# A change to a kernel

A Trainium2 kernel in raw Bass. Each change is traced through the code before it is run; then its result is given, and at the end why.

## The inputs

From the reference program:

~~~python
kernel_name = 'mk_dlrm_tower_d1_rec_r8_35d7d6'
~~~

The reference program's inputs, by name, type and shape:

~~~text
r_dense_t: float32 [512, 256]
ids: int32 [512, 26]
tbl_0: float32 [1000, 64]
tbl_1: float32 [1000, 64]
tbl_2: float32 [1000, 64]
tbl_3: float32 [1000, 64]
tbl_4: float32 [125000, 64]
tbl_5: float32 [1250, 64]
tbl_6: float32 [12500, 64]
tbl_7: float32 [12500, 64]
tbl_8: float32 [1250, 64]
tbl_9: float32 [1250, 64]
tbl_10: float32 [1000, 64]
tbl_11: float32 [125000, 64]
tbl_12: float32 [12500, 64]
tbl_13: float32 [1000, 64]
tbl_14: float32 [1250, 64]
tbl_15: float32 [1250, 64]
tbl_16: float32 [1250, 64]
tbl_17: float32 [125000, 64]
tbl_18: float32 [12500, 64]
tbl_19: float32 [1000, 64]
tbl_20: float32 [1250, 64]
tbl_21: float32 [1250, 64]
tbl_22: float32 [12500, 64]
tbl_23: float32 [1000, 64]
tbl_24: float32 [12500, 64]
tbl_25: float32 [12500, 64]
W_top1: float32 [768, 512]
b_top1: float32 [512]
W_top2: float32 [512, 256]
b_top2: float32 [256]
W_top3: float32 [256, 1]
L0_rec_Wd: float32 [128, 256]
L0_rec_gd: float32 [128]
L0_rec_bd: float32 [128]
L0_rec_Ws: float32 [128, 64]
L0_rec_gs: float32 [128]
L0_rec_bs: float32 [128]
L0_rec_Wsi: float32 [32, 26]
L0_rec_gsi: float32 [32]
L0_rec_bsi: float32 [32]
L0_rec_Wl: float32 [512, 528]
L0_rec_gl: float32 [512]
L0_rec_bl: float32 [512]
~~~

## The kernel

This version passes the check below. Parts that the changes do not touch are left out, as marked.

~~~python
from contextlib import ExitStack
import concourse.bass as bass
import numpy as np
from concourse import mybir
P = 128
BATCH, N_SPARSE, D_SPARSE, D_DENSE = 512, 26, 64, 256
E, PROJ, MAXD, DIMS_IN_USE = 128, 32, 512, 384
H1, H2 = 512, 256
EPS = 1e-5
QUARTERS = 4
QB = BATCH // QUARTERS
UNITS = 8
UB = QB // UNITS
TILES = QB * N_SPARSE // P
PERIOD = TILES // 2
BLOCK = 4
GROUPS = QB // BLOCK
CW = PROJ + 2
BT = BLOCK * PROJ
BW = BT + BLOCK + 1
HALVES = 2
HB = UB // BLOCK // HALVES
KD = D_DENSE // P
KZ = DIMS_IN_USE // P
KTOP = KZ + KD
K1, K2 = H1 // P, H2 // P
XROWS = 2 * PROJ + 2
PAIR_TILES = 6
HALFP = PROJ // 2
def chunk_pairs():
    need = [-(-(UB * N_SPARSE * (u + 1)) // (2 * P)) for u in range(UNITS)]
    return [(a, b) for a, b in zip([0] + need[:-1], need)]
# ... lines 33 to 36 left out
        lo, hi = UB * u, UB * (u + 1)
# ... lines 38 to 45 left out
CHUNKS = chunk_pairs()
MIX, MIX_COLS = segments()
def pair_rows():
    rows = []
    for kt in range(PAIR_TILES):
        for k in range(P):
            if kt < 4:
                rows.append((k % PROJ, 4 * kt + k // PROJ))
            else:
                rows.append((HALFP + k % HALFP, HALFP + 8 * (kt - 4) + k // HALFP))
    return rows
def tower(nc, tables, ids, bases, eye, ws, wmix, gs, bs, dense, wd, gd, bd, wl, wlx, gpq, bpq, fold, foldx, xscale,
          w1, b1, w2, b2, w3, gl, bl, out):
    f32, i32 = mybir.dt.float32, mybir.dt.int32
    ALU, ACT, AX = mybir.AluOpType, mybir.ActivationFunctionType, mybir.AxisListType
    scratch = nc.dram_tensor("pairs_scratch", (CW, PROJ, BLOCK, GROUPS), f32, kind="Internal").ap()
    ctx = ExitStack()
    with ctx:
        def sb(name, shape, dt=f32):
            return ctx.enter_context(nc.sbuf_tensor(name, shape, dt))
        def bank(name):
            return ctx.enter_context(nc.psum_tensor(name, [P, 512], f32))
        def sem(name):
            return ctx.enter_context(nc.semaphore(name))
# ... lines 70 to 72 left out
        eye_sb = sb("eye_sb", [P, P])
        emb = sb("emb", [P, TILES, D_SPARSE])
        embT = sb("embT", [P, 2, 2 * P])
        ws_sb = sb("ws_sb", [P, E])
        ws_mean = sb("ws_mean", [P, 1])
        sq1 = sb("sq1", [P, 2, 4, E])
        ss1 = sb("ss1", [P, 2, 4])
        std1 = sb("std1", [P, 2, 4])
        rstd1 = sb("rstd1", [P, 2, 4])
        yn = sb("yn", [P, TILES, E])
        mix_sb = sb("mix_sb", [P, MIX_COLS // PROJ, PROJ])
        mix_mean = sb("mix_mean", [P, MIX_COLS // PROJ])
        gs_sb = sb("gs_sb", [E, 1])
        bs_rep = sb("bs_rep", [N_SPARSE, E])
        shift = sb("shift", [E, PROJ])
# ... lines 88 to 93 left out
        crossed = sb("crossed", [P, BW, GROUPS])
        pairsT = sb("pairsT", [P, PAIR_TILES, QB])
        extraT = sb("extraT", [P, QB])
        dense_sb = sb("dense_sb", [P, KD, BATCH])
        wd_sb = sb("wd_sb", [P, KD, E])
        gd_sb = sb("gd_sb", [E, 1])
        bd_sb = sb("bd_sb", [E, 1])
        xstat = sb("xstat", [P, QUARTERS, 6])
        xmv = sb("xmv", [P, QUARTERS, 2])
        xstd = sb("xstd", [P, QUARTERS])
        xrstd = sb("xrstd", [P, QUARTERS])
        xn = sb("xn", [P, QUARTERS, E])
        xT = sb("xT", [E, QUARTERS, BLOCK, GROUPS])
        sx = sb("sx", [1, BATCH])
        ones = sb("ones", [P, 1])
        eps = sb("eps", [P, 1])
        wl_sb = sb("wl_sb", [P, PAIR_TILES, MAXD])
# ... lines 111 to 133 left out
        h2 = sb("h2", [P, K2, QB])
        y_all = sb("y_all", [1, QUARTERS, QB])
        pT = bank("pT")
        pY = ctx.enter_context(nc.psum_tensor("pY", [P, 2, 4, E], f32))
        pA = [bank("pA0"), bank("pA1")]
        pZ = [bank("pZ0"), bank("pZ1")]
        pW = bank("pW")
        ids_in = sem("ids_in")
        ws_in = sem("ws_in")
        dense_in = sem("dense_in")
        mix_in = sem("mix_in")
# ... lines 145 to 147 left out
        consts_ready = sem("consts_ready")
        ws_steps = sem("ws_steps")
        mix_steps = sem("mix_steps")
        x_projected = sem("x_projected")
        x_stats = sem("x_stats")
        x_std = sem("x_std")
        x_rstd = sem("x_rstd")
        x_normed = sem("x_normed")
        x_transposed = sem("x_transposed")
        x_ready = sem("x_ready")
        shift_made = sem("shift_made")
        shift_ready = sem("shift_ready")
        sx_made = sem("sx_made")
        sx_ready = sem("sx_ready")
# ... lines 162 to 175 left out
        yn_ready = sem("yn_ready")
# ... lines 177 to 183 left out
        t_ready = sem("t_ready")
        cross_done = sem("cross_done")
        cross_copied = sem("cross_copied")
        pairs_out = sem("pairs_out")
        pairs_in = sem("pairs_in")
        linked = sem("linked")
        link_stats = sem("link_stats")
        link_mean = sem("link_mean")
# ... lines 192 to 203 left out
        def after(eng, semaphore, value):
            if not (isinstance(value, int) and value <= 0):
                eng.wait_ge(semaphore, value)
        def quarters(eng, step, last_lag):
            for s in range(UNITS):
                step(0, s)
            with eng.Fori(1, QUARTERS) as i:
                for s in range(UNITS):
                    step(i, s)
            for s in range(last_lag + 1):
                step(QUARTERS, s)
        def unit(i, s, lag):
            q, u = (i, s - lag) if s >= lag else (i - 1, s - lag + UNITS)
            if isinstance(i, int) and (q < 0 or q >= QUARTERS):
                return None
            return q, u
        def quarter_step(i, s, at):
            return s == at and not (isinstance(i, int) and i == 0)
        LAG_Y, LAG_YN, LAG_A, LAG_Y2, LAG_T, LAG_Z = 1, 2, 2, 3, 4, 5
        SLOT_LINK, SLOT_TOP = 6, 7
        block = ctx.enter_context(nc.Block())
        @block.gpsimd
        def _(pool):
# ... lines 227 to 237 left out
        def _(sp):
            sp.dma_start(ids_sb[:, :], ids).then_inc(ids_in, 16)
            sp.dma_start(bases_sb[:, :], bases).then_inc(ids_in, 16)
            sp.dma_start(ws_sb[:, :], ws).then_inc(ws_in, 16)
            sp.dma_start(eye_sb[:, :], eye).then_inc(ws_in, 16)
            sp.dma_start(dense_sb[:, :, :], dense).then_inc(dense_in, 16)
            sp.dma_start(wd_sb[:, :, :], wd).then_inc(dense_in, 16)
            sp.dma_start(gd_sb[:, :], gd).then_inc(dense_in, 16)
            sp.dma_start(bd_sb[:, :], bd).then_inc(dense_in, 16)
            sp.dma_start(mix_sb[:, :, :], wmix).then_inc(mix_in, 16)
            sp.dma_start(gs_sb[:, :], gs).then_inc(mix_in, 16)
            sp.dma_start(bs_rep[:, :], bs.broadcast_to([N_SPARSE, E])).then_inc(mix_in, 16)
            sp.dma_start(wl_sb[:, :, :], wl).then_inc(wl_in, 16)
            sp.dma_start(wlx_sb[:, :], wlx).then_inc(wl_in, 16)
            sp.dma_start(gpq_sb[:, :, :], gpq).then_inc(wl_in, 16)
# ... lines 253 to 260 left out
            sp.dma_start(w3_sb[:, :], w3).then_inc(top_in, 16)
            sp.dma_start(gl_sb[:, :], gl).then_inc(top_in, 16)
            sp.dma_start(bl_sb[:, :], bl).then_inc(top_in, 16)
            sp.wait_ge(sx_ready, 1)
            sp.wait_ge(consts_ready, 1)
            def store_pairs(q):
                sp.wait_ge(cross_copied, HALVES * UNITS * (q + 1))
                for b4 in range(BLOCK):
                    sp.dma_start(scratch[0:PROJ, :, b4, :].rearrange("c p g -> p c g"),
                                 crossed[PROJ * b4:PROJ * (b4 + 1), PROJ * b4:PROJ * (b4 + 1), :]
                                 ).then_inc(pairs_out, 16)
                    sp.dma_start(scratch[PROJ:CW, :, b4, :].rearrange("c p g -> p c g"),
                                 crossed[PROJ * b4:PROJ * (b4 + 1), BT + b4:BW:BLOCK - b4, :]).then_inc(pairs_out, 16)
            def load_pairs(q):
                sp.wait_ge(pairs_out, 32 * BLOCK * (q + 1))
                rows = scratch.rearrange("c p b g -> c p (b g)")
                sp.dma_start(pairsT[:, 0:4, :],
                             rows[0:HALFP].rearrange("(t c) p b -> (c p) t b", t=4)).then_inc(pairs_in, 16)
                for t in range(2):
                    c0 = HALFP + 8 * t
                    sp.dma_start(pairsT[:, 4 + t, :], rows[c0:c0 + 8, HALFP:PROJ, :]).then_inc(pairs_in, 16)
                sp.dma_start(extraT[0:2 * PROJ, :],
                             rows[PROJ:CW].rearrange("c p b -> (c p) b")).then_inc(pairs_in, 16)
                sp.wait_ge(sx_ready, 1)
                sp.dma_start(extraT[2 * PROJ:2 * PROJ + 1, :], sx[0:1, bass.ts(q, QB)]).then_inc(pairs_in, 16)
            store_pairs(0)
            load_pairs(0)
            with sp.Fori(1, QUARTERS) as q:
                sp.wait_ge(pairs_in, 80 * q)
                store_pairs(q)
                sp.wait_ge(sx_ready, 1)
                sp.wait_ge(linked, q)
                load_pairs(q)
            sp.wait_ge(pW_free, QUARTERS + 1)
            sp.dma_start(out, y_all[:, :, :]).then_inc(y_out, 16)
            sp.wait_ge(y_out, 16)
        @block.tensor
        def _(pe):
            def prepare():
                pe.wait_ge(dense_in, 64)
                for t in range(QUARTERS):
                    for k in range(KD):
                        mm = nc.tensor.matmul(pW[:, E * t:E * (t + 1)], dense_sb[:, k, P * t:P * (t + 1)],
                                              wd_sb[:, k, :], start=k == 0, stop=k == KD - 1)
                mm.then_inc(x_projected, 1)
                pe.wait_ge(x_normed, 1)
                pe.wait_ge(ws_in, 32)
                for t in range(QUARTERS):
                    mm = nc.tensor.transpose(pA[0][:, P * t:P * (t + 1)], xn[:, t, :], eye_sb[:, :])
                mm.then_inc(x_transposed, 1)
            def prepare_mix():
                pe.wait_ge(mix_steps, 3)
                nc.tensor.matmul(pW[:, 0:PROJ], bs_rep[:, :], mix_sb[0:N_SPARSE, 0, :],
                                 start=True, stop=True).then_inc(shift_made, 1)
                pe.wait_ge(shift_ready, 1)
                pe.wait_ge(x_ready, 1)
                nc.tensor.matmul(pW[0:1, :], ones[:, :], xT[:, :, :, :].rearrange("e q b g -> e (q b g)"),
                                 start=True, stop=True).then_inc(sx_made, 1)
            def prepare_link():
                pe.wait_ge(fold_ready, 1)
                pe.wait_ge(sx_ready, 1)
                for k in range(PAIR_TILES):
                    nc.tensor.matmul(pW[0:XROWS, :], fold_sb[:, k, :], wl_sb[:, k, :], start=k == 0, stop=False)
                nc.tensor.matmul(pW[0:XROWS, :], foldx_sb[:, :], wlx_sb[:, :],
                                 start=False, stop=True).then_inc(wx_made, 1)
# ... lines 326 to 342 left out
            def stage_y(q, u):
                n = UNITS * q + u
                lo, hi = CHUNKS[u]
                pe.wait_ge(embT_ready, n + 1)
                after(pe, yn_ready, n)
                for j in range(hi - lo):
                    for t in range(2):
                        rows = slice(D_SPARSE * t, D_SPARSE * (t + 1))
                        mm = nc.tensor.matmul(pY[:, t, j, :], embT[rows, u % 2, P * j:P * (j + 1)], ws_sb[rows, :],
                                              start=True, stop=True)
                mm.then_inc(projected, 1)
            def stage_a(q, u):
                n = UNITS * q + u
                pe.wait_ge(yn_ready, n + 1)
                after(pe, y2_ready, n - 1)
                segs = MIX[u % len(MIX)]
                for t, first, count, col in segs:
                    tile = PERIOD * (u // len(MIX)) + t
                    mm = nc.tensor.matmul(
                        pA[u % 2][:, PROJ * first:PROJ * (first + count)], yn[:, tile, :],
                        mix_sb[:, col // PROJ:col // PROJ + count, :].rearrange("p b c -> p (b c)"),
                        start=t == segs[0][0], stop=t == segs[-1][0], skip_group_check=True)
                mm.then_inc(mixed, 1)
            def stage_z(q, u):
                n = UNITS * q + u
                pe.wait_ge(t_ready, n + 1)
                pe.wait_ge(x_placed, n + 1)
                for h in range(HALVES):
                    after(pe, cross_copied, HALVES * (n - 1) + h + 1)
                    for j in range(HB):
                        block_tx = tx[:, u % 2, HB * h + j]
                        mm = nc.tensor.matmul(pZ[h][:, BW * j:BW * (j + 1)], block_tx[:, 0:BT],
                                              block_tx, start=True, stop=True)
                    mm.then_inc(cross_done, 1)
            def link(q):
                pe.wait_ge(pairs_in, 80 * (q + 1))
                pe.wait_ge(pW_free, q + 1)
                for k in range(PAIR_TILES):
                    nc.tensor.matmul(pW[:, :], pairsT[:, k, :], wl_sb[:, k, :], start=k == 0, stop=False)
                nc.tensor.matmul(pW[:, :], extraT[0:XROWS, :], wx[:, :], start=False, stop=True).then_inc(linked, 1)
            def transpose_z(q):
                pe.wait_ge(z_ready, q + 1)
                for k in range(KZ):
                    mm = nc.tensor.transpose(pW[:, P * k:P * (k + 1)], zn[:, P * k:P * (k + 1)], eye_sb[:, :])
                mm.then_inc(z_transposed, 1)
# ... lines 388 to 408 left out
            def step(i, s):
                if quarter_step(i, s, SLOT_TOP):
                    transpose_z(i - 1)
                if (at := unit(i, s, LAG_Z)):
                    stage_z(*at)
                if quarter_step(i, s, SLOT_TOP):
                    top1(i - 1)
                if (at := unit(i, s, 0)):
                    stage_t(*at)
                if quarter_step(i, s, SLOT_LINK):
                    link(i - 1)
                if isinstance(i, int) and i == 0:
                    if s == 1:
                        pe.wait_ge(ws_steps, 3)
                    if s == 2:
                        prepare_mix()
                    if s == 5:
                        prepare_link()
                    if s == 6:
                        prepare_top()
                if (at := unit(i, s, LAG_Y)):
                    stage_y(*at)
                if quarter_step(i, s, SLOT_TOP):
                    top2(i - 1)
                if (at := unit(i, s, LAG_A)):
                    stage_a(*at)
                if quarter_step(i, s, SLOT_TOP):
                    top3(i - 1)
            prepare()
            quarters(pe, step, UNITS - 1)
        @block.scalar
        def _(act):
            act.wait_ge(consts_ready, 1)
            act.wait_ge(x_stats, 2 * QUARTERS)
            act.activation(xstd[:, :], xmv[:, :, 1], ACT.Sqrt, bias=eps[:, :]).then_inc(x_std, 1)
            def make_sx():
                act.wait_ge(sx_made, 1)
                act.activation(sx[:, :], pW[0:1, :], ACT.Copy).then_inc(sx_ready, 1)
            def copy_embT(q, u):
                n = UNITS * q + u
                w = P * (CHUNKS[u][1] - CHUNKS[u][0])
                act.wait_ge(transposed, n + 1)
                after(act, projected, n - 1)
                act.activation(embT[:, u % 2, 0:w], pT[:, 0:w], ACT.Copy).then_inc(embT_ready, 1)
            def square1(q, u):
                n = UNITS * q + u
                w = 2 * (CHUNKS[u][1] - CHUNKS[u][0])
                act.wait_ge(projected, n + 1)
                after(act, std1_ready, n - 1)
                for t in range(w):
                    a = act.activation(sq1[:, u % 2, t, :], pY[:, t % 2, t // 2, :], ACT.Square, accum_out=ss1[:, u % 2, t:t + 1])
                a.then_inc(summed1, 1)
            def root1(q, u):
                n = UNITS * q + u
                w = 2 * (CHUNKS[u][1] - CHUNKS[u][0])
                act.wait_ge(summed1, n + 1)
                after(act, rstd1_ready, n - 1)
                act.activation(std1[:, u % 2, 0:w], ss1[:, u % 2, 0:w], ACT.Sqrt, bias=eps[:, :],
                               scale=1.0 / E).then_inc(std1_ready, 1)
            def square2(q, u):
                n = UNITS * q + u
                act.wait_ge(y2_ready, n + 1)
                after(act, summed2, n - 1)
                act.activation(sq2[:, u % 2], y2[:, u % 2], ACT.Square).then_inc(squared2, 1)
# ... lines 473 to 478 left out
            def copy_cross(q, u):
                n = UNITS * q + u
                for h in range(HALVES):
                    act.wait_ge(cross_done, HALVES * n + h + 1)
                    if u == 0 and h == 0:
                        after(act, pairs_out, 32 * BLOCK * q)
                    g = (UB // BLOCK) * u + HB * h
                    act.activation(crossed[:, :, g:g + HB].rearrange("p c g -> p g c"),
                                   pZ[h][:, 0:HB * BW].rearrange("p (g c) -> p g c", c=BW),
# ... lines 488 to 501 left out
            def relu2(q):
                act.wait_ge(top2_done, q + 1)
                for c in range(K2):
                    a = act.activation(h2[:, c, :], pW[:, QB * c:QB * (c + 1)], ACT.Relu, bias=b2_sb[:, c:c + 1])
                a.then_inc(h2_ready, 1)
            def step(i, s):
                if quarter_step(i, s, SLOT_TOP):
                    copy_hz(i - 1)
                if (at := unit(i, s, LAG_Y)):
                    copy_embT(*at)
                if (at := unit(i, s, LAG_Z)):
                    copy_cross(*at)
                if quarter_step(i, s, SLOT_TOP):
                    relu1(i - 1)
                if (at := unit(i, s, LAG_Y2)):
                    square2(*at)
                if isinstance(i, int) and i == 0 and s == 2:
                    make_sx()
                if quarter_step(i, s, SLOT_TOP):
                    relu2(i - 1)
                if (at := unit(i, s, LAG_Y)):
                    square1(*at)
                    root1(*at)
                if quarter_step(i, s, SLOT_LINK):
                    root_link(i - 1)
                if (at := unit(i, s, LAG_Y2)):
                    root2(*at)
            quarters(act, step, UNITS - 1)
        @block.vector
        def _(dve):
            V = nc.vector
            def prepare():
                V.memset(ones[:, :], 1.0)
                V.memset(tx[:, :, :, BW - 1:BW], 1.0)
                V.memset(extraT[2 * PROJ:3 * PROJ, :], 1.0)
                V.memset(eps[:, :], EPS).then_inc(consts_ready, 1)
                dve.wait_ge(ids_in, 32)
                V.tensor_tensor(rows_sb[:, :], ids_sb[:, :], bases_sb[:, :], ALU.add).then_inc(rows_ready, 1)
                dve.wait_ge(ws_in, 32)
                V.tensor_reduce(ws_mean[:, :], ws_sb[:, :], AX.X, ALU.add).then_inc(ws_steps, 1)
                dve.wait_ge(ws_steps, 1)
                V.tensor_scalar(ws_mean[:, :], ws_mean[:, :], 1.0 / E, None, ALU.mult).then_inc(ws_steps, 1)
                dve.wait_ge(ws_steps, 2)
                V.tensor_scalar(ws_sb[:, :], ws_sb[:, :], ws_mean[:, :], None, ALU.subtract).then_inc(ws_steps, 1)
                dve.wait_ge(x_projected, 1)
                for t in range(QUARTERS):
                    V.bn_stats(xstat[:, t, :], pW[:, E * t:E * (t + 1)]).then_inc(x_stats, 1)
                dve.wait_ge(x_stats, QUARTERS)
                for t in range(QUARTERS):
                    V.bn_aggr(xmv[:, t, :], xstat[:, t, :]).then_inc(x_stats, 1)
                dve.wait_ge(x_std, 1)
                V.reciprocal(xrstd[:, :], xstd[:, :]).then_inc(x_rstd, 1)
                dve.wait_ge(x_rstd, 1)
                dve.wait_ge(x_stats, 2 * QUARTERS)
                for t in range(QUARTERS):
                    v = V.tensor_scalar(xn[:, t, :], pW[:, E * t:E * (t + 1)], xmv[:, t, 0:1], xrstd[:, t:t + 1],
                                        ALU.subtract, ALU.mult)
                v.then_inc(x_normed, 1)
                dve.wait_ge(mix_in, 48)
                V.tensor_reduce(mix_mean[:, :], mix_sb[:, :, :], AX.X, ALU.add).then_inc(mix_steps, 1)
                dve.wait_ge(mix_steps, 1)
                V.tensor_scalar(mix_mean[:, :], mix_mean[:, :], 1.0 / PROJ, None, ALU.mult).then_inc(mix_steps, 1)
                dve.wait_ge(x_transposed, 1)
                dve.wait_ge(dense_in, 64)
                V.tensor_scalar(xT[:, :, :, :].rearrange("e q b g -> e (q b g)"), pA[0][:, :], gd_sb[:, :], bd_sb[:, :],
                                ALU.mult, ALU.add).then_inc(x_ready, 1)
                dve.wait_ge(mix_steps, 2)
                V.tensor_tensor(mix_sb[:, :, :], mix_sb[:, :, :],
                                mix_mean[:, :, None].broadcast_to([P, MIX_COLS // PROJ, PROJ]),
                                ALU.subtract).then_inc(mix_steps, 1)
            def make_shift():
                dve.wait_ge(shift_made, 1)
                V.tensor_copy(shift[:, :], pW[:, 0:PROJ]).then_inc(shift_ready, 1)
            def fold_link():
                dve.wait_ge(wl_in, 112)
                V.tensor_tensor(gg[:, :], gpq_sb[:, 0, :], gpq_sb[:, 1, :], ALU.mult).then_inc(gg_ready, 1)
                V.scalar_tensor_tensor(fold_sb[:, :, XROWS - 1], bpq_sb[:, 0, :], float(E), bpq_sb[:, 1, :],
                                       ALU.mult, ALU.mult).then_inc(fold_ready, 1)
            def scale_link():
                dve.wait_ge(wx_made, 1)
                V.tensor_scalar(wx[:, :], pW[0:XROWS, :], xscale_sb[:, :], None, ALU.mult).then_inc(wx_ready, 1)
                dve.wait_ge(gg_ready, 1)
                for k in range(PAIR_TILES):
                    V.tensor_scalar(wl_sb[:, k, :], wl_sb[:, k, :], gg[:, k:k + 1], None,
                                    ALU.mult).then_inc(wl_ready, 1)
            def scale_top():
                dve.wait_ge(bias1_made, 1)
                dve.wait_ge(top_in, 112)
                V.tensor_tensor(bias1[:, :], pW[:, 0:K1], b1_sb[:, :], ALU.add).then_inc(pW_free, 1)
                for k in range(KZ):
                    V.tensor_scalar(w1_sb[:, k, :], w1_sb[:, k, :], gl_sb[:, k:k + 1], None,
                                    ALU.mult).then_inc(w1_ready, 1)
# ... lines 594 to 599 left out
            def norm1(q, u):
                n = UNITS * q + u
                lo, hi = 2 * CHUNKS[u][0], 2 * CHUNKS[u][1]
                m = (hi - lo) // 2
                dve.wait_ge(rstd1_ready, n + 1)
                after(dve, mixed, n - UNITS + 2)
                V.tensor_tensor(yn[:, lo:hi, :].rearrange("p (j t) e -> p t j e", t=2), pY[:, :, 0:m, :],
                                rstd1[:, u % 2, 0:2 * m].rearrange("p (j t) -> p t j", t=2)[:, :, :, None]
                                .broadcast_to([P, 2, m, E]), ALU.mult).then_inc(yn_ready, 1)
            def affine2(q, u):
                n = UNITS * q + u
                dve.wait_ge(mixed, n + 1)
# ... lines 612 to 639 left out
                                y2[:, u % 2].rearrange("e (g b) c -> e g b c", b=BLOCK),
                                rstd2[:, u % 2].rearrange("e (g b) -> e g b", b=BLOCK)[:, :, :, None]
                                .broadcast_to([E, UB // BLOCK, BLOCK, PROJ]), ALU.mult).then_inc(t_ready, 1)
            def link_norm(q):
                dve.wait_ge(linked, q + 1)
                V.bn_stats(wstat[:, :], pW[:, :]).then_inc(link_stats, 1)
                dve.wait_ge(consts_ready, 1)
# ... lines 647 to 655 left out
                y_q = y_all[:, q, :] if isinstance(q, int) else y_all[:, bass.ds(q, 1), :].rearrange("o q b -> o (q b)")
                V.tensor_scalar(y_q, pW[0:1, 0:QB], 1.0, None, ALU.mult).then_inc(pW_free, 1)
            def step(i, s):
                if isinstance(i, int) and i == 0:
                    if s == 2:
                        make_shift()
                    if s == 5:
                        fold_link()
                        scale_link()
                    if s == 6:
                        scale_top()
                if (at := unit(i, s, LAG_Y2)):
                    affine2(*at)
                if (at := unit(i, s, LAG_YN)):
# ... lines 670 to 676 left out
                    link_norm(i - 1)
                if (at := unit(i, s, LAG_Y2)):
                    sum2(*at)
                if quarter_step(i, s, SLOT_TOP):
                    copy_y(i - 1)
            prepare()
            quarters(dve, step, UNITS - 1)
def kernel(**inputs):
    import concourse.bacc as bacc
    from concourse.bass_utils import run_bass_kernel_spmd
# ... lines 687 to 689 left out
    starts = np.cumsum([0] + [t.shape[0] for t in tables[:-1]]).astype(np.int32)
    bases = np.tile(starts, BATCH).reshape(QUARTERS * TILES, P).T
    ids = a["ids"].reshape(QUARTERS * TILES, P).T
    ws = np.concatenate([a["L0_rec_Ws"].T] * 2)
    wmix = np.zeros((P, MIX_COLS // PROJ, PROJ), f32)
    for u, segs in enumerate(MIX):
        for t, first, count, col in segs:
# ... lines 697 to 734 left out
    args = [nc.dram_tensor(k, v.shape, mybir.dt.from_np(v.dtype), kind="ExternalInput").ap() for k, v in arrays.items()]
    out = nc.dram_tensor("out_y", (1, QUARTERS, QB), mybir.dt.float32, kind="ExternalOutput").ap()
# ... lines 737 to 741 left out
~~~

## The check

Each version is built for the chip and then run in the instruction-level simulator with its race detector on. The run must end, and the outputs must be finite and agree with the reference within bounds. A version can fail by a data race, a semaphore race, a deadlock, NaN or inf, wrong values, a read of memory that it has not written, or a refusal by the build. The simulator fills memory that was never written with NaN and refuses most reads of bytes that still belong to an earlier tile. The race detector takes semaphore waits and drains, with what follows from them, as order. Queue order serves between TensorE's matmuls and transposes, except in the row-tile case below; on another engine it does not order a compute instruction's write after an earlier compute instruction's read, whatever the distance. It also counts as data races, when nothing orders them, two engines on one PSUM bank and 32-partition quadrant, reads included; two matmuls from different row tiles of one tiling mode into one bank and quadrant; and two Pool instructions in which different Q7 cores both read or both write the same 16 partitions, the cores being counted from each operand's start partition. A wait on an engine's compute instruction covers its earlier compute instructions. Most reads of SBUF or PSUM bytes last written under another tensor's name are refused, padding included.

## Change 1, to the kernel above

~~~diff
--- before.py
+++ after.py
@@ -15,7 +15,6 @@
 PERIOD = TILES // 2
 BLOCK = 4
 GROUPS = QB // BLOCK
-CW = PROJ + 2
 BT = BLOCK * PROJ
 BW = BT + BLOCK + 1
 HALVES = 2
@@ -25,8 +24,9 @@
 KTOP = KZ + KD
 K1, K2 = H1 // P, H2 // P
 XROWS = 2 * PROJ + 2
-PAIR_TILES = 6
-HALFP = PROJ // 2
+QT = P // PROJ
+PAIR_TILES = PROJ // QT
+RELAY = 2
 def chunk_pairs():
     need = [-(-(UB * N_SPARSE * (u + 1)) // (2 * P)) for u in range(UNITS)]
     return [(a, b) for a, b in zip([0] + need[:-1], need)]
@@ -46,19 +46,11 @@
 CHUNKS = chunk_pairs()
 MIX, MIX_COLS = segments()
 def pair_rows():
-    rows = []
-    for kt in range(PAIR_TILES):
-        for k in range(P):
-            if kt < 4:
-                rows.append((k % PROJ, 4 * kt + k // PROJ))
-            else:
-                rows.append((HALFP + k % HALFP, HALFP + 8 * (kt - 4) + k // HALFP))
-    return rows
+    return [(k % PROJ, QT * kt + k // PROJ) for kt in range(PAIR_TILES) for k in range(P)]
 def tower(nc, tables, ids, bases, eye, ws, wmix, gs, bs, dense, wd, gd, bd, wl, wlx, gpq, bpq, fold, foldx, xscale,
           w1, b1, w2, b2, w3, gl, bl, out):
     f32, i32 = mybir.dt.float32, mybir.dt.int32
     ALU, ACT, AX = mybir.AluOpType, mybir.ActivationFunctionType, mybir.AxisListType
-    scratch = nc.dram_tensor("pairs_scratch", (CW, PROJ, BLOCK, GROUPS), f32, kind="Internal").ap()
     ctx = ExitStack()
     with ctx:
         def sb(name, shape, dt=f32):
@@ -73,8 +65,8 @@
         eye_sb = sb("eye_sb", [P, P])
         emb = sb("emb", [P, TILES, D_SPARSE])
         embT = sb("embT", [P, 2, 2 * P])
-        ws_sb = sb("ws_sb", [P, E])
-        ws_mean = sb("ws_mean", [P, 1])
+        ws_sb = sb("ws_sb", [P, 2, E])
+        ws_mean = sb("ws_mean", [P, 2])
         sq1 = sb("sq1", [P, 2, 4, E])
         ss1 = sb("ss1", [P, 2, 4])
         std1 = sb("std1", [P, 2, 4])
@@ -134,7 +126,7 @@
         h2 = sb("h2", [P, K2, QB])
         y_all = sb("y_all", [1, QUARTERS, QB])
         pT = bank("pT")
-        pY = ctx.enter_context(nc.psum_tensor("pY", [P, 2, 4, E], f32))
+        pY = [bank("pY0"), bank("pY1")]
         pA = [bank("pA0"), bank("pA1")]
         pZ = [bank("pZ0"), bank("pZ1")]
         pW = bank("pW")
@@ -148,6 +140,7 @@
         consts_ready = sem("consts_ready")
         ws_steps = sem("ws_steps")
         mix_steps = sem("mix_steps")
+        mix_ready = sem("mix_ready")
         x_projected = sem("x_projected")
         x_stats = sem("x_stats")
         x_std = sem("x_std")
@@ -184,8 +177,7 @@
         t_ready = sem("t_ready")
         cross_done = sem("cross_done")
         cross_copied = sem("cross_copied")
-        pairs_out = sem("pairs_out")
-        pairs_in = sem("pairs_in")
+        relaid = sem("relaid")
         linked = sem("linked")
         link_stats = sem("link_stats")
         link_mean = sem("link_mean")
@@ -220,7 +212,8 @@
         def quarter_step(i, s, at):
             return s == at and not (isinstance(i, int) and i == 0)
         LAG_Y, LAG_YN, LAG_A, LAG_Y2, LAG_T, LAG_Z = 1, 2, 2, 3, 4, 5
-        SLOT_LINK, SLOT_TOP = 6, 7
+        SLOT_RELAY, SLOT_LINK, SLOT_TOP = (1, 4), 6, 7
+        LINK_SPLIT = 5
         block = ctx.enter_context(nc.Block())
         @block.gpsimd
         def _(pool):
@@ -238,15 +231,15 @@
         def _(sp):
             sp.dma_start(ids_sb[:, :], ids).then_inc(ids_in, 16)
             sp.dma_start(bases_sb[:, :], bases).then_inc(ids_in, 16)
-            sp.dma_start(ws_sb[:, :], ws).then_inc(ws_in, 16)
+            sp.dma_start(ws_sb[:, :, :], ws).then_inc(ws_in, 16)
             sp.dma_start(eye_sb[:, :], eye).then_inc(ws_in, 16)
+            sp.dma_start(mix_sb[:, :, :], wmix).then_inc(mix_in, 16)
+            sp.dma_start(gs_sb[:, :], gs).then_inc(mix_in, 16)
+            sp.dma_start(bs_rep[:, :], bs.broadcast_to([N_SPARSE, E])).then_inc(mix_in, 16)
             sp.dma_start(dense_sb[:, :, :], dense).then_inc(dense_in, 16)
             sp.dma_start(wd_sb[:, :, :], wd).then_inc(dense_in, 16)
             sp.dma_start(gd_sb[:, :], gd).then_inc(dense_in, 16)
             sp.dma_start(bd_sb[:, :], bd).then_inc(dense_in, 16)
-            sp.dma_start(mix_sb[:, :, :], wmix).then_inc(mix_in, 16)
-            sp.dma_start(gs_sb[:, :], gs).then_inc(mix_in, 16)
-            sp.dma_start(bs_rep[:, :], bs.broadcast_to([N_SPARSE, E])).then_inc(mix_in, 16)
             sp.dma_start(wl_sb[:, :, :], wl).then_inc(wl_in, 16)
             sp.dma_start(wlx_sb[:, :], wlx).then_inc(wl_in, 16)
             sp.dma_start(gpq_sb[:, :, :], gpq).then_inc(wl_in, 16)
@@ -261,64 +254,34 @@
             sp.dma_start(w3_sb[:, :], w3).then_inc(top_in, 16)
             sp.dma_start(gl_sb[:, :], gl).then_inc(top_in, 16)
             sp.dma_start(bl_sb[:, :], bl).then_inc(top_in, 16)
-            sp.wait_ge(sx_ready, 1)
-            sp.wait_ge(consts_ready, 1)
-            def store_pairs(q):
-                sp.wait_ge(cross_copied, HALVES * UNITS * (q + 1))
-                for b4 in range(BLOCK):
-                    sp.dma_start(scratch[0:PROJ, :, b4, :].rearrange("c p g -> p c g"),
-                                 crossed[PROJ * b4:PROJ * (b4 + 1), PROJ * b4:PROJ * (b4 + 1), :]
-                                 ).then_inc(pairs_out, 16)
-                    sp.dma_start(scratch[PROJ:CW, :, b4, :].rearrange("c p g -> p c g"),
-                                 crossed[PROJ * b4:PROJ * (b4 + 1), BT + b4:BW:BLOCK - b4, :]).then_inc(pairs_out, 16)
-            def load_pairs(q):
-                sp.wait_ge(pairs_out, 32 * BLOCK * (q + 1))
-                rows = scratch.rearrange("c p b g -> c p (b g)")
-                sp.dma_start(pairsT[:, 0:4, :],
-                             rows[0:HALFP].rearrange("(t c) p b -> (c p) t b", t=4)).then_inc(pairs_in, 16)
-                for t in range(2):
-                    c0 = HALFP + 8 * t
-                    sp.dma_start(pairsT[:, 4 + t, :], rows[c0:c0 + 8, HALFP:PROJ, :]).then_inc(pairs_in, 16)
-                sp.dma_start(extraT[0:2 * PROJ, :],
-                             rows[PROJ:CW].rearrange("c p b -> (c p) b")).then_inc(pairs_in, 16)
-                sp.wait_ge(sx_ready, 1)
-                sp.dma_start(extraT[2 * PROJ:2 * PROJ + 1, :], sx[0:1, bass.ts(q, QB)]).then_inc(pairs_in, 16)
-            store_pairs(0)
-            load_pairs(0)
-            with sp.Fori(1, QUARTERS) as q:
-                sp.wait_ge(pairs_in, 80 * q)
-                store_pairs(q)
-                sp.wait_ge(sx_ready, 1)
-                sp.wait_ge(linked, q)
-                load_pairs(q)
             sp.wait_ge(pW_free, QUARTERS + 1)
             sp.dma_start(out, y_all[:, :, :]).then_inc(y_out, 16)
             sp.wait_ge(y_out, 16)
         @block.tensor
         def _(pe):
-            def prepare():
+            def project_x():
                 pe.wait_ge(dense_in, 64)
                 for t in range(QUARTERS):
                     for k in range(KD):
                         mm = nc.tensor.matmul(pW[:, E * t:E * (t + 1)], dense_sb[:, k, P * t:P * (t + 1)],
                                               wd_sb[:, k, :], start=k == 0, stop=k == KD - 1)
                 mm.then_inc(x_projected, 1)
+            def prepare_shift():
+                pe.wait_ge(mix_ready, 1)
+                nc.tensor.matmul(pZ[0][:, 0:PROJ], bs_rep[:, :], mix_sb[0:N_SPARSE, 0, :],
+                                 start=True, stop=True).then_inc(shift_made, 1)
+            def transpose_x():
                 pe.wait_ge(x_normed, 1)
-                pe.wait_ge(ws_in, 32)
                 for t in range(QUARTERS):
-                    mm = nc.tensor.transpose(pA[0][:, P * t:P * (t + 1)], xn[:, t, :], eye_sb[:, :])
+                    mm = nc.tensor.transpose(pZ[1][:, P * t:P * (t + 1)], xn[:, t, :], eye_sb[:, :])
                 mm.then_inc(x_transposed, 1)
-            def prepare_mix():
-                pe.wait_ge(mix_steps, 3)
-                nc.tensor.matmul(pW[:, 0:PROJ], bs_rep[:, :], mix_sb[0:N_SPARSE, 0, :],
-                                 start=True, stop=True).then_inc(shift_made, 1)
+            def sum_x():
                 pe.wait_ge(shift_ready, 1)
                 pe.wait_ge(x_ready, 1)
-                nc.tensor.matmul(pW[0:1, :], ones[:, :], xT[:, :, :, :].rearrange("e q b g -> e (q b g)"),
+                nc.tensor.matmul(pZ[0][0:1, :], ones[:, :], xT[:, :, :, :].rearrange("e q b g -> e (q b g)"),
                                  start=True, stop=True).then_inc(sx_made, 1)
             def prepare_link():
                 pe.wait_ge(fold_ready, 1)
-                pe.wait_ge(sx_ready, 1)
                 for k in range(PAIR_TILES):
                     nc.tensor.matmul(pW[0:XROWS, :], fold_sb[:, k, :], wl_sb[:, k, :], start=k == 0, stop=False)
                 nc.tensor.matmul(pW[0:XROWS, :], foldx_sb[:, :], wlx_sb[:, :],
@@ -344,16 +307,16 @@
                 n = UNITS * q + u
                 lo, hi = CHUNKS[u]
                 pe.wait_ge(embT_ready, n + 1)
-                after(pe, yn_ready, n)
+                after(pe, yn_ready, n - 1)
                 for j in range(hi - lo):
-                    for t in range(2):
-                        rows = slice(D_SPARSE * t, D_SPARSE * (t + 1))
-                        mm = nc.tensor.matmul(pY[:, t, j, :], embT[rows, u % 2, P * j:P * (j + 1)], ws_sb[rows, :],
-                                              start=True, stop=True)
+                    mm = nc.tensor.matmul(pY[u % 2][:, 2 * E * j:2 * E * (j + 1)], embT[:, u % 2, P * j:P * (j + 1)],
+                                          ws_sb[:, :, :].rearrange("p t e -> p (t e)"), start=True, stop=True)
                 mm.then_inc(projected, 1)
             def stage_a(q, u):
                 n = UNITS * q + u
                 pe.wait_ge(yn_ready, n + 1)
+                if isinstance(q, int) and q == 0 and u < len(MIX):
+                    pe.wait_ge(mix_ready, u + 1)
                 after(pe, y2_ready, n - 1)
                 segs = MIX[u % len(MIX)]
                 for t, first, count, col in segs:
@@ -367,6 +330,8 @@
                 n = UNITS * q + u
                 pe.wait_ge(t_ready, n + 1)
                 pe.wait_ge(x_placed, n + 1)
+                if isinstance(q, int) and n == 0:
+                    pe.wait_ge(sx_ready, 1)
                 for h in range(HALVES):
                     after(pe, cross_copied, HALVES * (n - 1) + h + 1)
                     for j in range(HB):
@@ -374,11 +339,14 @@
                         mm = nc.tensor.matmul(pZ[h][:, BW * j:BW * (j + 1)], block_tx[:, 0:BT],
                                               block_tx, start=True, stop=True)
                     mm.then_inc(cross_done, 1)
-            def link(q):
-                pe.wait_ge(pairs_in, 80 * (q + 1))
+            def link_first(q):
+                pe.wait_ge(relaid, RELAY * (q + 1) + 1)
                 pe.wait_ge(pW_free, q + 1)
-                for k in range(PAIR_TILES):
+                for k in range(LINK_SPLIT):
                     nc.tensor.matmul(pW[:, :], pairsT[:, k, :], wl_sb[:, k, :], start=k == 0, stop=False)
+            def link_rest(q):
+                for k in range(LINK_SPLIT, PAIR_TILES):
+                    nc.tensor.matmul(pW[:, :], pairsT[:, k, :], wl_sb[:, k, :], start=False, stop=False)
                 nc.tensor.matmul(pW[:, :], extraT[0:XROWS, :], wx[:, :], start=False, stop=True).then_inc(linked, 1)
             def transpose_z(q):
                 pe.wait_ge(z_ready, q + 1)
@@ -411,39 +379,48 @@
                     transpose_z(i - 1)
                 if (at := unit(i, s, LAG_Z)):
                     stage_z(*at)
-                if quarter_step(i, s, SLOT_TOP):
-                    top1(i - 1)
                 if (at := unit(i, s, 0)):
                     stage_t(*at)
-                if quarter_step(i, s, SLOT_LINK):
-                    link(i - 1)
                 if isinstance(i, int) and i == 0:
                     if s == 1:
                         pe.wait_ge(ws_steps, 3)
+                if quarter_step(i, s, SLOT_TOP):
+                    top1(i - 1)
+                if quarter_step(i, s, SLOT_LINK):
+                    link_rest(i - 1)
+                if (at := unit(i, s, LAG_Y)):
+                    stage_y(*at)
+                if isinstance(i, int) and i == 0:
+                    if s == 0:
+                        project_x()
+                    if s == 1:
+                        prepare_shift()
                     if s == 2:
-                        prepare_mix()
+                        transpose_x()
+                    if s == 3:
+                        sum_x()
+                if (at := unit(i, s, LAG_A)):
+                    stage_a(*at)
+                if isinstance(i, int) and i == 0:
                     if s == 5:
                         prepare_link()
                     if s == 6:
                         prepare_top()
-                if (at := unit(i, s, LAG_Y)):
-                    stage_y(*at)
                 if quarter_step(i, s, SLOT_TOP):
                     top2(i - 1)
-                if (at := unit(i, s, LAG_A)):
-                    stage_a(*at)
-                if quarter_step(i, s, SLOT_TOP):
                     top3(i - 1)
-            prepare()
+                if quarter_step(i, s, SLOT_LINK - 1):
+                    link_first(i - 1)
+            pe.wait_ge(ws_in, 32)
             quarters(pe, step, UNITS - 1)
         @block.scalar
         def _(act):
-            act.wait_ge(consts_ready, 1)
-            act.wait_ge(x_stats, 2 * QUARTERS)
-            act.activation(xstd[:, :], xmv[:, :, 1], ACT.Sqrt, bias=eps[:, :]).then_inc(x_std, 1)
+            def root_x():
+                act.wait_ge(x_stats, 2 * QUARTERS)
+                act.activation(xstd[:, :], xmv[:, :, 1], ACT.Sqrt, bias=eps[:, :]).then_inc(x_std, 1)
             def make_sx():
                 act.wait_ge(sx_made, 1)
-                act.activation(sx[:, :], pW[0:1, :], ACT.Copy).then_inc(sx_ready, 1)
+                act.activation(sx[:, :], pZ[0][0:1, :], ACT.Copy).then_inc(sx_ready, 1)
             def copy_embT(q, u):
                 n = UNITS * q + u
                 w = P * (CHUNKS[u][1] - CHUNKS[u][0])
@@ -456,7 +433,7 @@
                 act.wait_ge(projected, n + 1)
                 after(act, std1_ready, n - 1)
                 for t in range(w):
-                    a = act.activation(sq1[:, u % 2, t, :], pY[:, t % 2, t // 2, :], ACT.Square, accum_out=ss1[:, u % 2, t:t + 1])
+                    a = act.activation(sq1[:, u % 2, t, :], pY[u % 2][:, E * t:E * (t + 1)], ACT.Square, accum_out=ss1[:, u % 2, t:t + 1])
                 a.then_inc(summed1, 1)
             def root1(q, u):
                 n = UNITS * q + u
@@ -480,8 +457,8 @@
                 n = UNITS * q + u
                 for h in range(HALVES):
                     act.wait_ge(cross_done, HALVES * n + h + 1)
-                    if u == 0 and h == 0:
-                        after(act, pairs_out, 32 * BLOCK * q)
+                    if u % (UNITS // RELAY) == 0 and h == 0:
+                        after(act, relaid, RELAY * (q - 1) + u // (UNITS // RELAY) + 2)
                     g = (UB // BLOCK) * u + HB * h
                     act.activation(crossed[:, :, g:g + HB].rearrange("p c g -> p g c"),
                                    pZ[h][:, 0:HB * BW].rearrange("p (g c) -> p g c", c=BW),
@@ -509,23 +486,27 @@
                     copy_hz(i - 1)
                 if (at := unit(i, s, LAG_Y)):
                     copy_embT(*at)
+                if (at := unit(i, s, LAG_Y2)):
+                    square2(*at)
                 if (at := unit(i, s, LAG_Z)):
                     copy_cross(*at)
                 if quarter_step(i, s, SLOT_TOP):
                     relu1(i - 1)
-                if (at := unit(i, s, LAG_Y2)):
-                    square2(*at)
-                if isinstance(i, int) and i == 0 and s == 2:
-                    make_sx()
-                if quarter_step(i, s, SLOT_TOP):
-                    relu2(i - 1)
                 if (at := unit(i, s, LAG_Y)):
                     square1(*at)
                     root1(*at)
+                if isinstance(i, int) and i == 0:
+                    if s == 1:
+                        root_x()
+                    if s == 4:
+                        make_sx()
+                if quarter_step(i, s, SLOT_TOP):
+                    relu2(i - 1)
                 if quarter_step(i, s, SLOT_LINK):
                     root_link(i - 1)
                 if (at := unit(i, s, LAG_Y2)):
                     root2(*at)
+            act.wait_ge(consts_ready, 1)
             quarters(act, step, UNITS - 1)
         @block.vector
         def _(dve):
@@ -533,45 +514,50 @@
             def prepare():
                 V.memset(ones[:, :], 1.0)
                 V.memset(tx[:, :, :, BW - 1:BW], 1.0)
-                V.memset(extraT[2 * PROJ:3 * PROJ, :], 1.0)
+                V.memset(extraT[2 * PROJ:3 * PROJ, :], 1.0).then_inc(relaid, 1)
                 V.memset(eps[:, :], EPS).then_inc(consts_ready, 1)
                 dve.wait_ge(ids_in, 32)
                 V.tensor_tensor(rows_sb[:, :], ids_sb[:, :], bases_sb[:, :], ALU.add).then_inc(rows_ready, 1)
                 dve.wait_ge(ws_in, 32)
-                V.tensor_reduce(ws_mean[:, :], ws_sb[:, :], AX.X, ALU.add).then_inc(ws_steps, 1)
+                V.tensor_reduce(ws_mean[:, :], ws_sb[:, :, :], AX.X, ALU.add).then_inc(ws_steps, 1)
                 dve.wait_ge(ws_steps, 1)
                 V.tensor_scalar(ws_mean[:, :], ws_mean[:, :], 1.0 / E, None, ALU.mult).then_inc(ws_steps, 1)
                 dve.wait_ge(ws_steps, 2)
-                V.tensor_scalar(ws_sb[:, :], ws_sb[:, :], ws_mean[:, :], None, ALU.subtract).then_inc(ws_steps, 1)
+                V.tensor_tensor(ws_sb[:, :, :], ws_sb[:, :, :], ws_mean[:, :, None].broadcast_to([P, 2, E]),
+                                ALU.subtract).then_inc(ws_steps, 1)
+            def centre_mix(u):
+                first = MIX[u][0][3] // PROJ
+                last = (MIX[u + 1][0][3] if u + 1 < len(MIX) else MIX_COLS) // PROJ
+                part, mean = mix_sb[:, first:last, :], mix_mean[:, first:last]
+                dve.wait_ge(mix_in, 48)
+                V.tensor_reduce(mean, part, AX.X, ALU.add).then_inc(mix_steps, 1)
+                dve.wait_ge(mix_steps, 2 * u + 1)
+                V.tensor_scalar(mean, mean, 1.0 / PROJ, None, ALU.mult).then_inc(mix_steps, 1)
+                dve.wait_ge(mix_steps, 2 * u + 2)
+                V.tensor_tensor(part, part, mean[:, :, None].broadcast_to([P, last - first, PROJ]),
+                                ALU.subtract).then_inc(mix_ready, 1)
+            def stats_x():
                 dve.wait_ge(x_projected, 1)
                 for t in range(QUARTERS):
                     V.bn_stats(xstat[:, t, :], pW[:, E * t:E * (t + 1)]).then_inc(x_stats, 1)
                 dve.wait_ge(x_stats, QUARTERS)
                 for t in range(QUARTERS):
                     V.bn_aggr(xmv[:, t, :], xstat[:, t, :]).then_inc(x_stats, 1)
+            def norm_x():
                 dve.wait_ge(x_std, 1)
                 V.reciprocal(xrstd[:, :], xstd[:, :]).then_inc(x_rstd, 1)
                 dve.wait_ge(x_rstd, 1)
-                dve.wait_ge(x_stats, 2 * QUARTERS)
                 for t in range(QUARTERS):
                     v = V.tensor_scalar(xn[:, t, :], pW[:, E * t:E * (t + 1)], xmv[:, t, 0:1], xrstd[:, t:t + 1],
                                         ALU.subtract, ALU.mult)
                 v.then_inc(x_normed, 1)
-                dve.wait_ge(mix_in, 48)
-                V.tensor_reduce(mix_mean[:, :], mix_sb[:, :, :], AX.X, ALU.add).then_inc(mix_steps, 1)
-                dve.wait_ge(mix_steps, 1)
-                V.tensor_scalar(mix_mean[:, :], mix_mean[:, :], 1.0 / PROJ, None, ALU.mult).then_inc(mix_steps, 1)
+            def affine_x():
                 dve.wait_ge(x_transposed, 1)
-                dve.wait_ge(dense_in, 64)
-                V.tensor_scalar(xT[:, :, :, :].rearrange("e q b g -> e (q b g)"), pA[0][:, :], gd_sb[:, :], bd_sb[:, :],
-                                ALU.mult, ALU.add).then_inc(x_ready, 1)
-                dve.wait_ge(mix_steps, 2)
-                V.tensor_tensor(mix_sb[:, :, :], mix_sb[:, :, :],
-                                mix_mean[:, :, None].broadcast_to([P, MIX_COLS // PROJ, PROJ]),
-                                ALU.subtract).then_inc(mix_steps, 1)
+                V.tensor_scalar(xT[:, :, :, :].rearrange("e q b g -> e (q b g)"), pZ[1][:, :], gd_sb[:, :],
+                                bd_sb[:, :], ALU.mult, ALU.add).then_inc(x_ready, 1)
             def make_shift():
                 dve.wait_ge(shift_made, 1)
-                V.tensor_copy(shift[:, :], pW[:, 0:PROJ]).then_inc(shift_ready, 1)
+                V.tensor_copy(shift[:, :], pZ[0][:, 0:PROJ]).then_inc(shift_ready, 1)
             def fold_link():
                 dve.wait_ge(wl_in, 112)
                 V.tensor_tensor(gg[:, :], gpq_sb[:, 0, :], gpq_sb[:, 1, :], ALU.mult).then_inc(gg_ready, 1)
@@ -580,8 +566,9 @@
             def scale_link():
                 dve.wait_ge(wx_made, 1)
                 V.tensor_scalar(wx[:, :], pW[0:XROWS, :], xscale_sb[:, :], None, ALU.mult).then_inc(wx_ready, 1)
+            def scale_wl(tiles):
                 dve.wait_ge(gg_ready, 1)
-                for k in range(PAIR_TILES):
+                for k in tiles:
                     V.tensor_scalar(wl_sb[:, k, :], wl_sb[:, k, :], gg[:, k:k + 1], None,
                                     ALU.mult).then_inc(wl_ready, 1)
             def scale_top():
@@ -600,12 +587,11 @@
             def norm1(q, u):
                 n = UNITS * q + u
                 lo, hi = 2 * CHUNKS[u][0], 2 * CHUNKS[u][1]
-                m = (hi - lo) // 2
+                w = hi - lo
                 dve.wait_ge(rstd1_ready, n + 1)
                 after(dve, mixed, n - UNITS + 2)
-                V.tensor_tensor(yn[:, lo:hi, :].rearrange("p (j t) e -> p t j e", t=2), pY[:, :, 0:m, :],
-                                rstd1[:, u % 2, 0:2 * m].rearrange("p (j t) -> p t j", t=2)[:, :, :, None]
-                                .broadcast_to([P, 2, m, E]), ALU.mult).then_inc(yn_ready, 1)
+                V.tensor_tensor(yn[:, lo:hi, :], pY[u % 2][:, 0:w * E].rearrange("p (t e) -> p t e", e=E),
+                                rstd1[:, u % 2, 0:w, None].broadcast_to([P, w, E]), ALU.mult).then_inc(yn_ready, 1)
             def affine2(q, u):
                 n = UNITS * q + u
                 dve.wait_ge(mixed, n + 1)
@@ -640,6 +626,21 @@
                                 y2[:, u % 2].rearrange("e (g b) c -> e g b c", b=BLOCK),
                                 rstd2[:, u % 2].rearrange("e (g b) -> e g b", b=BLOCK)[:, :, :, None]
                                 .broadcast_to([E, UB // BLOCK, BLOCK, PROJ]), ALU.mult).then_inc(t_ready, 1)
+            def relay(q, part):
+                width = GROUPS // RELAY
+                groups = slice(width * part, width * (part + 1))
+                dve.wait_ge(cross_copied, HALVES * (UNITS * q + UNITS // RELAY * (part + 1)))
+                for b4 in range(BLOCK):
+                    rows, at = slice(PROJ * b4, PROJ * (b4 + 1)), GROUPS * b4 + width * part
+                    for j in range(QT):
+                        V.tensor_copy(pairsT[PROJ * j:PROJ * (j + 1), :, at:at + width],
+                                      crossed[rows, PROJ * b4 + j:PROJ * (b4 + 1):QT, groups])
+                    V.tensor_copy(extraT[0:PROJ, at:at + width], crossed[rows, BT + b4, groups])
+                    last = V.tensor_copy(extraT[PROJ:2 * PROJ, at:at + width], crossed[rows, BW - 1, groups])
+                if part == RELAY - 1:
+                    last = V.tensor_copy(extraT[2 * PROJ:2 * PROJ + 1, :],
+                                         sx[0:1, QB * q:QB * (q + 1)] if isinstance(q, int) else sx[0:1, bass.ts(q, QB)])
+                last.then_inc(relaid, 1)
             def link_norm(q):
                 dve.wait_ge(linked, q + 1)
                 V.bn_stats(wstat[:, :], pW[:, :]).then_inc(link_stats, 1)
@@ -656,14 +657,22 @@
                 y_q = y_all[:, q, :] if isinstance(q, int) else y_all[:, bass.ds(q, 1), :].rearrange("o q b -> o (q b)")
                 V.tensor_scalar(y_q, pW[0:1, 0:QB], 1.0, None, ALU.mult).then_inc(pW_free, 1)
             def step(i, s):
-                if isinstance(i, int) and i == 0:
-                    if s == 2:
-                        make_shift()
-                    if s == 5:
-                        fold_link()
-                        scale_link()
-                    if s == 6:
-                        scale_top()
+                first = isinstance(i, int) and i == 0
+                if first and s == 1:
+                    stats_x()
+                if first and s == 2:
+                    norm_x()
+                    make_shift()
+                if first and s == 3:
+                    affine_x()
+                if first and s == 5:
+                    fold_link()
+                    scale_link()
+                if first and s == 6:
+                    scale_wl(range(0, PAIR_TILES // 2))
+                    scale_top()
+                if first and s == 7:
+                    scale_wl(range(PAIR_TILES // 2, PAIR_TILES))
                 if (at := unit(i, s, LAG_Y2)):
                     affine2(*at)
                 if (at := unit(i, s, LAG_YN)):
@@ -677,9 +686,15 @@
                     link_norm(i - 1)
                 if (at := unit(i, s, LAG_Y2)):
                     sum2(*at)
+                if first and s < len(MIX) - 1:
+                    centre_mix(s + 1)
+                for part in range(RELAY):
+                    if quarter_step(i, s, SLOT_RELAY[part]):
+                        relay(i - 1, part)
                 if quarter_step(i, s, SLOT_TOP):
                     copy_y(i - 1)
             prepare()
+            centre_mix(0)
             quarters(dve, step, UNITS - 1)
 def kernel(**inputs):
     import concourse.bacc as bacc
@@ -690,7 +705,8 @@
     starts = np.cumsum([0] + [t.shape[0] for t in tables[:-1]]).astype(np.int32)
     bases = np.tile(starts, BATCH).reshape(QUARTERS * TILES, P).T
     ids = a["ids"].reshape(QUARTERS * TILES, P).T
-    ws = np.concatenate([a["L0_rec_Ws"].T] * 2)
+    ws = np.zeros((P, 2, E), f32)
+    ws[:D_SPARSE, 0] = ws[D_SPARSE:, 1] = a["L0_rec_Ws"].T
     wmix = np.zeros((P, MIX_COLS // PROJ, PROJ), f32)
     for u, segs in enumerate(MIX):
         for t, first, count, col in segs:
~~~

### Trace

1. The diff in order.
 - Constants: `PAIR_TILES` goes from 6 to 8, with `QT` = 4 and `RELAY` = 2; `CW`, `HALFP` and the DRAM `scratch` go; `pair_rows` lists all 1024 pairs.
 - `ws_sb` becomes [128, 2, 128] and `ws_mean` [128, 2]; `pY` becomes two named banks.
 - Semaphores: `mix_ready` and `relaid` are added; `pairs_out` and `pairs_in` go. The SP queue loses its store and load loops.
 - PE: the x preparation splits into `project_x`, `prepare_shift`, `transpose_x` and `sum_x`, using `pZ`. `stage_y` uses one block matmul per pair, `link` splits in two, and the order inside `step` changes.
 - ACT: `root_x` moves into `step`, `make_sx` moves from s=2 to s=4 there, and `square2` moves ahead of `copy_cross`.
 - DVE: `prepare` splits into `centre_mix`, `stats_x`, `norm_x` and `affine_x`; `scale_wl` is separated; `relay` is new.
 - Host: `ws` becomes block diagonal.

2. pY. `need` is 2, 4, 5, 7, 9, 10, 12, 13, so a chunk has at most 2 pairs and a matmul's columns end at 512, one bank. Is the reuse of `pY[u % 2]` ordered? Unit n waits `after(pe, yn_ready, n - 1)`, which means `norm1` of unit n-2 is done. That `norm1` follows `rstd1_ready`, and through it the ACT squares on the same bank. UNITS = 8 is even, so parity holds across quarters. The zeros in `ws[:D_SPARSE, 0] = ws[D_SPARSE:, 1] = ...` keep the two tiles apart; a zero half has mean 0 and stays 0.

3. relaid counts. The memset gives 1 and each `relay` part gives 1. `link_first(0)` waits 3, the memset and both parts of quarter 0. `copy_cross` waits: q=0,u=0 gives 0 and is skipped; q=0,u=4 gives 1; q=1,u=0 gives 2; q=1,u=4 gives 3; q=3,u=4 gives 7. Each covers the half of `crossed` about to be overwritten. Only DVE increments it.

4. relay contents. For j=1, b4=2, part=1, the output is `pairsT[32:64, :, 80:96]` and the input `crossed[64:96, 65:96:4, 16:32]`, both [32, 8, 16]. Row k = 32j + p of tile kt holds pair (p, 4kt + j), as `pair_rows` says. Starts are at multiples of 32 and both sides are SBUF. Row 64 gets sx and row 65 keeps the memset's 1.0. Does `relay(q)` overwrite what `link(q-1)` still reads? DVE passed `dve.wait_ge(linked, q + 1)` in `link_norm(q-1)` at step (q, 6), before `relay(q)` at (q+1, 1), so it does not.

5. Early banks. `prepare_shift` writes `pZ[0]` and `make_shift` reads it; `sum_x` waits `shift_ready` and `x_ready` before rewriting it. `transpose_x` writes `pZ[1]`, and `affine_x` signals `x_ready`. `stage_z` for n=0 waits `sx_ready`, closing both banks. The removed `dense_in` wait in `affine_x` is carried through `x_transposed`, since PE waited `dense_in` 64 in `project_x`. The removed `x_stats` wait in `norm_x` is carried through ACT and `x_std`.

6. Mix. `centre_mix(u)` waits for 2u+1 and 2u+2 on `mix_steps`, matching two increments per call. `stage_a` needs `mix_ready` u+1; the calls come before step 0 and at the ends of steps 0, 1 and so on, ahead of the `stage_a` that needs each.

7. Now the cross-engine order in the prologue. At s=2, `norm_x` needs `x_std`, which ACT produces at the end of step 1; `make_shift` needs `prepare_shift` from PE step 1. At s=3, `affine_x` needs `transpose_x`, which PE issues at step 2 before that step's `stage_a`. `sum_x` at PE step 3 needs only the opening of DVE step 3. These proceed.

8. s=5: what must PE pass before `prepare_link`? The new order is `stage_z`, `stage_t`, `stage_y`, then `if (at := unit(i, s, LAG_A)): stage_a(*at)`, and only then `if s == 5: prepare_link()`. With LAG_A = 2 the unit is (0, 3), n=3, so `pe.wait_ge(yn_ready, n + 1)` wants 4.

9. Who makes the fourth `yn_ready`? Only `norm1(0, 3)` on DVE. DVE's step 5 opens with `fold_link()` and `scale_link()`, ahead of `affine2` and of `if (at := unit(i, s, LAG_YN)):`. `scale_link` starts with `dve.wait_ge(wx_made, 1)`. Only the last matmul of `prepare_link` increments `wx_made`.

10. The body under the LAG_YN line is left out, so the call of `norm1` is not printed. Its place is bounded: the printed parts of `step` before that line do not call it, so it comes after `scale_link` within a step. LAG_YN = 2 gives unit 0 at s=2, unit 1 at s=3, unit 2 at s=4 and unit 3 at s=5. If `norm1` has that lag, as the guard's name says, `yn_ready` is 3 when DVE reaches `scale_link`. PE then waits for 4 in `stage_a`, DVE waits for `wx_made`, and each needed increment lies behind the other's wait in its own queue.

11. Can another order release it? The Trainium skill's page on PSUM gives VectorE's queue as strict FIFO. Its TensorE page lets only LDWEIGHTS be pulled ahead, with MATMULs in program order. Neither `norm1` nor `prepare_link`'s final matmul can pass the blocked wait. Before the change, `prepare_link` stood ahead of `stage_y` and `stage_a`, so `wx_made` came without `yn_ready` 4.

12. The same shape stands at s=6: `prepare_top` now follows `stage_a(0, 4)`, which wants `yn_ready` 5, while DVE's `scale_top` waits `bias1_made` before `norm1(0, 4)`. `bias1_made` is presumably raised in the left-out `prepare_top`; the run would not get that far.

13. Remaining places. `scale_wl` for tiles 4 to 7 now follows `scale_top`, so `pW_free` no longer covers it, but `relaid` 3 is a later DVE increment and does. The host lines that use `pair_rows` are left out, so the symmetric folding of weights cannot be checked.

14. Weighing. No race was found in the printed lines, and the relay indices agree. The cycle at s=5 is met on every schedule, in the first quarter, before any output: PE in `stage_a(0, 3)` on `yn_ready` 4, DVE in `scale_link` on `wx_made` 1. The one reservation is the unprinted call of `norm1` under the LAG_YN guard. The forecast is a deadlock.

Verdict before the run: it deadlocks (chance of passing: 6 in 100).

### Result

The version deadlocked.

~~~text
DeadlockException: Deadlock detected!
simulate(): machine quiescent with 6 timeline(s) still parked — deadlock:
  Core 0: DVE waits for PE, PE waits for DVE.
  The program has branches, so an instruction said to be still to come may never run.
  Core 0: DVE is stuck at I-1567 (TensorScalarPtr, kernel.py:568): wx_made (Sem124) is 0 and must be >= 1. PE I-522 (Matmult, kernel.py:287) would add 1, but comes 13 instructions after I-508, where PE is stuck.
  Core 0: PE is stuck at I-508 (EventSemaphore, just before kernel.py:324): yn_ready (Sem143) is 3 and must be >= 4. DVE I-1576 (TensorTensor, kernel.py:593) would add 1, but comes 5 instructions after I-1567, where DVE is stuck; 12 more instructions would add to it.
  Core 0: ACT is stuck at I-1072 (EventSemaphore, just before kernel.py:449): y2_ready (Sem145) is 2 and must be >= 3. DVE I-1571 (TensorScalarPtr, kernel.py:600) would add 1, but comes 2 instructions after I-1567, where DVE is stuck; 13 more instructions would add to it.
  Core 0: SP is stuck at I-417 (DMACopy, kernel.py:258): pW_free (Sem168) is 0 and must be >= 5. DVE I-1592 (TensorTensor, kernel.py:577) would add 1, but comes 16 instructions after I-1567, where DVE is stuck; 2 more instructions would add to it.
  Core 0: PL is stuck at I-199 (RegisterMove, just before kernel.py:227): transposed (Sem137) is 6 and must be >= 7. PE I-534 (Matmult, kernel.py:303) would add 1, but comes 21 instructions after I-508, where PE is stuck; 9 more instructions would add to it.
~~~

## Trying a fix

Steps 8 to 10 found it: PE stops in `stage_a(0, 3)` with `yn_ready` 3 of 4, DVE in `scale_link` with `wx_made` 0 of 1. Step 12 names its twin at s=6. With DVE left alone, both preparations must precede `stage_a`; one PE move cures both.

~~~diff
--- before.py
+++ after.py
@@ -400,11 +400,10 @@
                     if s == 3:
                         sum_x()
-                if (at := unit(i, s, LAG_A)):
-                    stage_a(*at)
-                if isinstance(i, int) and i == 0:
                     if s == 5:
                         prepare_link()
                     if s == 6:
                         prepare_top()
+                if (at := unit(i, s, LAG_A)):
+                    stage_a(*at)
                 if quarter_step(i, s, SLOT_TOP):
                     top2(i - 1)
~~~

At s=5 `stage_y(0, 4)` needs only `yn_ready` 3, so `prepare_link` can raise `wx_made` before PE waits for 4. `pW` is free by then, since `transpose_x` waited `x_normed`. At s=6 `stage_y(0, 5)` needs 4, which DVE step 5 supplies. The left-out `prepare_top` is the main risk: a wait there on all `wl_ready` counts would block against the split `scale_wl`. A later fault may also have been hidden, but a pass is likely. Chance of passing: 85 in 100.

The patched version passed the check.

The pass confirms the new PE order: `prepare_link` and `prepare_top` are reached before `stage_a` waits, and no second fault shows. The patched version was not run on a chip. It cures the fault, giving up only the placing of `stage_a` ahead of the two preparations in the first quarter. The `prepare_top` half rests on left-out lines and was not tested alone. Moving `scale_link` and `scale_top` behind the `norm1` call in DVE's `step` would break the printed cycle too, so the PE order is not the only place to mend; that version was not run, and the `norm1` call is in left-out lines.

## Why change 1 failed

The deciding rule comes from the code's waits and the Trainium skill's queue pages: VectorE is strict FIFO, and on PE only LDWEIGHTS may be pulled ahead, so an increment queued behind a blocked wait cannot come first. In the kernel before the change, `prepare_link()` stood ahead of `stage_y` and `stage_a`, which protected the same DVE lines. A chip would hang too (not run).

The trace in hindsight. Steps 8 to 10 decided it, and they hold. Step 10 rested on the unprinted `norm1` call under the LAG_YN guard; the message places I-1576 5 instructions after I-1567, which settles that doubt. Step 12 rested on the unprinted `prepare_top` for `bias1_made`; the failing run stops before it, and the patched version moves both preparations at once, so that second cycle was never seen by itself. The host folding named in step 13 stays unseen; the patched version's agreement with the reference speaks for it.

To carry over. When a one-off preparation is moved later inside one engine's pipelined step, list the waits it now stands behind. For each, check that the awaited increment does not itself depend, directly or through another engine, on a wait for that preparation.
